# Deferred duplicate counting in the node stage, reordered node products, and filler matmuls before the lookup tiles

A Trainium2 kernel in raw Bass, reviewed for correctness before it was run.

## The reference

~~~python
import numpy as np
import jax
import jax.numpy as jnp
def _softmax(x, axis=-1):
    return jax.nn.softmax(x, axis=axis)
def _gelu(x):
    return jax.nn.gelu(x, approximate=True)
def _silu(x):
    return jax.nn.silu(x)
def _sigmoid(x):
    return jax.nn.sigmoid(x)
def _layernorm(x, axis=-1, eps=1e-05):
    m = jnp.mean(x, axis=axis, keepdims=True)
    v = jnp.var(x, axis=axis, keepdims=True)
    return (x - m) / jnp.sqrt(v + eps)
def _scatter_add(tgt, idx, src, axis=0):
    return tgt.at[idx].add(src)
def _segment_sum(src, seg, n):
    return jax.ops.segment_sum(src, seg, n)
kernel_name = 'mk_gnn_ffn_d1_gnn_r8_9b30be'
def setup_inputs(seed: int=0):
    np.random.seed(seed)
    _w = jnp.asarray
    def _rec_inputs():
        import jax
        import jax.numpy as jnp
        _gk = jax.random.key(seed)
        x = -6.415e-05 + 1 * jax.random.normal(jax.random.fold_in(_gk, 1), (1250, 512), jnp.float32)
        _s = jax.random.randint(jax.random.fold_in(_gk, 2), (10000,), 0, 1250, jnp.int32)
        _d = jax.random.randint(jax.random.fold_in(_gk, 3), (10000,), 0, 1250, jnp.int32)
        _loop = jnp.arange(1250, dtype=jnp.int32)
        src = jnp.concatenate([_s, _d, _loop])
        dst = jnp.concatenate([_d, _s, _loop])
        _o = jnp.argsort(dst, stable=True)
        src = src[_o]
        dst = dst[_o]
        edge_attr_64 = 0.000279952 + 1.00013 * jax.random.normal(jax.random.fold_in(_gk, 11), (21250, 64), jnp.float32)
        return (x, src, dst, edge_attr_64)
    x, src, dst, edge_attr_64 = _rec_inputs()
    def _L0_gnn_setup():
        import jax, jax.numpy as jnp
        import numpy as np
        N_NODES = 2500
        N_EDGES = 40000
        HIDDEN = 512
        EDGE_DIM = 64
        LN_EPS = 1e-05
        def mish(x):
            return x * jnp.tanh(jax.nn.softplus(x))
        key = jax.random.key(seed)
        ks = jax.random.split(key, 8)
        s = lambda fan_in: 1.0 / np.sqrt(fan_in)
        return {'x': jax.random.normal(ks[0], (N_NODES, HIDDEN), dtype=jnp.float32), 'edge_index': jax.random.randint(ks[1], (2, N_EDGES), 0, N_NODES, dtype=jnp.int64), 'edge_attr': jax.random.normal(ks[2], (N_EDGES, EDGE_DIM), dtype=jnp.float32), 'W1': jax.random.normal(ks[3], (2 * HIDDEN + EDGE_DIM, HIDDEN), dtype=jnp.float32) * s(2 * HIDDEN + EDGE_DIM), 'b1': jnp.zeros((HIDDEN,), dtype=jnp.float32), 'W2': jax.random.normal(ks[4], (HIDDEN, HIDDEN), dtype=jnp.float32) * s(HIDDEN), 'b2': jnp.zeros((HIDDEN,), dtype=jnp.float32), 'W3': jax.random.normal(ks[5], (2 * HIDDEN, HIDDEN), dtype=jnp.float32) * s(2 * HIDDEN), 'b3': jnp.zeros((HIDDEN,), dtype=jnp.float32), 'W4': jax.random.normal(ks[6], (HIDDEN, HIDDEN), dtype=jnp.float32) * s(HIDDEN), 'b4': jnp.zeros((HIDDEN,), dtype=jnp.float32), 'gamma': jnp.ones((HIDDEN,), dtype=jnp.float32), 'beta': jnp.zeros((HIDDEN,), dtype=jnp.float32)}
    _L0_gnn_all = _L0_gnn_setup()
    _L0_gnn_in = {k: v for k, v in _L0_gnn_all.items() if k in ('W1', 'b1', 'W2', 'b2', 'W3', 'b3', 'W4', 'b4', 'gamma', 'beta')}
    del _L0_gnn_all
    def _L0_ffn_setup():
        import jax, jax.numpy as jnp
        import numpy as np
        from jax import lax
        N_HEADS = 8
        D_KEYS = 128
        HALF = D_KEYS // 2
        N_KEYS = 256
        TOP_K = 8
        D_MODEL = 512
        def _forward(queries, Wq, bq, keys, w_down, w_up):
            N, T, D = queries.shape
            x = queries.reshape(-1, D)
            q = (x @ Wq + bq).reshape(-1, N_HEADS, D_KEYS)
            q1, q2 = (q[..., :HALF], q[..., HALF:])
            s1 = jnp.einsum('bhc,hnc->bhn', q1, keys[:, 0])
            s2 = jnp.einsum('bhc,hnc->bhn', q2, keys[:, 1])
            s1t, i1 = lax.top_k(s1, TOP_K)
            s2t, i2 = lax.top_k(s2, TOP_K)
            all_scores = (s1t[..., :, None] + s2t[..., None, :]).reshape(-1, N_HEADS, TOP_K * TOP_K)
            all_idx = (i1[..., :, None] * N_KEYS + i2[..., None, :]).reshape(-1, N_HEADS, TOP_K * TOP_K)
            scores, best = lax.top_k(all_scores, TOP_K)
            indices = jnp.take_along_axis(all_idx, best, axis=-1)
            w_d = w_down[indices]
            w_u = w_up[indices]
            inner = jnp.einsum('bd,bhkd->bhk', x, w_d)
            vals = jax.nn.relu(inner) * jax.nn.softmax(scores, axis=-1)
            out = jnp.einsum('bhk,bhkd->bd', vals, w_u)
            return out.reshape(N, T, D)
        key = jax.random.key(seed)
        ks = jax.random.split(key, 6)
        N, T = (2, 1024)
        queries = jax.random.normal(ks[0], (N, T, D_MODEL), dtype=jnp.float32)
        Wq = jax.random.normal(ks[1], (D_MODEL, N_HEADS * D_KEYS), dtype=jnp.float32) / np.sqrt(D_MODEL)
        bq = jnp.zeros((N_HEADS * D_KEYS,), dtype=jnp.float32)
        bound = 1.0 / np.sqrt(HALF)
        keys = jax.random.uniform(ks[2], (N_HEADS, 2, N_KEYS, HALF), dtype=jnp.float32, minval=-bound, maxval=bound)
        w_down = jax.random.normal(ks[3], (N_KEYS * N_KEYS, D_MODEL), dtype=jnp.float32) * 0.02
        w_up = jax.random.normal(ks[4], (N_KEYS * N_KEYS, D_MODEL), dtype=jnp.float32) * 0.02
        return {'queries': queries, 'Wq': Wq, 'bq': bq, 'keys': keys, 'w_down': w_down, 'w_up': w_up}
    _L0_ffn_all = _L0_ffn_setup()
    _L0_ffn_in = {k: v for k, v in _L0_ffn_all.items() if k in ('Wq', 'bq', 'keys', 'w_down', 'w_up')}
    del _L0_ffn_all
    return {'x': x, 'src': src, 'dst': dst, 'edge_attr_64': edge_attr_64, 'L0_gnn_W1': _L0_gnn_in['W1'], 'L0_gnn_b1': _L0_gnn_in['b1'], 'L0_gnn_W2': _L0_gnn_in['W2'], 'L0_gnn_b2': _L0_gnn_in['b2'], 'L0_gnn_W3': _L0_gnn_in['W3'], 'L0_gnn_b3': _L0_gnn_in['b3'], 'L0_gnn_W4': _L0_gnn_in['W4'], 'L0_gnn_b4': _L0_gnn_in['b4'], 'L0_gnn_gamma': _L0_gnn_in['gamma'], 'L0_gnn_beta': _L0_gnn_in['beta'], 'L0_ffn_Wq': _L0_ffn_in['Wq'], 'L0_ffn_bq': _L0_ffn_in['bq'], 'L0_ffn_keys': _L0_ffn_in['keys'], 'L0_ffn_w_down': _L0_ffn_in['w_down'], 'L0_ffn_w_up': _L0_ffn_in['w_up']}
def reference(x, src, dst, edge_attr_64, L0_gnn_W1, L0_gnn_b1, L0_gnn_W2, L0_gnn_b2, L0_gnn_W3, L0_gnn_b3, L0_gnn_W4, L0_gnn_b4, L0_gnn_gamma, L0_gnn_beta, L0_ffn_Wq, L0_ffn_bq, L0_ffn_keys, L0_ffn_w_down, L0_ffn_w_up):
    import jax
    import jax.numpy as jnp
    def _L0_gnn_ref(x, edge_index, edge_attr, W1, b1, W2, b2, W3, b3, W4, b4, gamma, beta):
        import jax, jax.numpy as jnp
        import numpy as np
        N_NODES = 2500
        N_EDGES = 40000
        HIDDEN = 512
        EDGE_DIM = 64
        LN_EPS = 1e-05
        def mish(x):
            return x * jnp.tanh(jax.nn.softplus(x))
        src, dst = (edge_index[0], edge_index[1])
        edge_feat = jnp.concatenate([x[src], x[dst], edge_attr], axis=-1)
        h = mish(edge_feat @ W1 + b1)
        messages = mish(h @ W2 + b2)
        agg = jax.ops.segment_sum(messages, dst, num_segments=x.shape[0])
        u = mish(jnp.concatenate([x, agg], axis=-1) @ W3 + b3)
        out = u @ W4 + b4
        y = x + out
        mu = jnp.mean(y, axis=-1, keepdims=True)
        var = jnp.mean(jnp.square(y - mu), axis=-1, keepdims=True)
        return (y - mu) * jax.lax.rsqrt(var + LN_EPS) * gamma + beta
    def _L0_ffn_ref(queries, Wq, bq, keys, w_down, w_up):
        import jax, jax.numpy as jnp
        import numpy as np
        from jax import lax
        N_HEADS = 8
        D_KEYS = 128
        HALF = D_KEYS // 2
        N_KEYS = 256
        TOP_K = 8
        D_MODEL = 512
        def _forward(queries, Wq, bq, keys, w_down, w_up):
            N, T, D = queries.shape
            x = queries.reshape(-1, D)
            q = (x @ Wq + bq).reshape(-1, N_HEADS, D_KEYS)
            q1, q2 = (q[..., :HALF], q[..., HALF:])
            s1 = jnp.einsum('bhc,hnc->bhn', q1, keys[:, 0])
            s2 = jnp.einsum('bhc,hnc->bhn', q2, keys[:, 1])
            s1t, i1 = lax.top_k(s1, TOP_K)
            s2t, i2 = lax.top_k(s2, TOP_K)
            all_scores = (s1t[..., :, None] + s2t[..., None, :]).reshape(-1, N_HEADS, TOP_K * TOP_K)
            all_idx = (i1[..., :, None] * N_KEYS + i2[..., None, :]).reshape(-1, N_HEADS, TOP_K * TOP_K)
            scores, best = lax.top_k(all_scores, TOP_K)
            indices = jnp.take_along_axis(all_idx, best, axis=-1)
            w_d = w_down[indices]
            w_u = w_up[indices]
            inner = jnp.einsum('bd,bhkd->bhk', x, w_d)
            vals = jax.nn.relu(inner) * jax.nn.softmax(scores, axis=-1)
            out = jnp.einsum('bhk,bhkd->bd', vals, w_u)
            return out.reshape(N, T, D)
        return _forward(queries, Wq, bq, keys, w_down, w_up)
    edge_index = jnp.stack([src, dst])
    x = x + _L0_gnn_ref(_layernorm(x, axis=-1), edge_index, edge_attr_64, L0_gnn_W1, L0_gnn_b1, L0_gnn_W2, L0_gnn_b2, L0_gnn_W3, L0_gnn_b3, L0_gnn_W4, L0_gnn_b4, L0_gnn_gamma, L0_gnn_beta)
    x = x + _L0_ffn_ref(_layernorm(x, axis=-1)[None], L0_ffn_Wq, L0_ffn_bq, L0_ffn_keys, L0_ffn_w_down, L0_ffn_w_up)[0]
    return x
_drawn_inputs = setup_inputs
def setup_inputs(seed=0):
    import zlib
    import numpy as np
    out = dict(_drawn_inputs(seed))
    spreads = {'L0_gnn_b1': (0.0, 0.1),
     'L0_gnn_b2': (0.0, 0.1),
     'L0_gnn_b3': (0.0, 0.494),
     'L0_gnn_b4': (0.0, 0.377),
     'L0_gnn_gamma': (1.0, 0.2),
     'L0_gnn_beta': (0.0, 0.1),
     'L0_ffn_bq': (0.0, 0.8)}
    factors = {'L0_ffn_Wq': 8.0, 'L0_ffn_keys': 8.0, 'L0_ffn_w_down': 8.0, 'L0_ffn_w_up': 8.0}
    for name, (base, spread) in spreads.items():
        noise = np.random.default_rng([zlib.crc32(name.encode()), seed]).standard_normal(out[name].shape)
        drawn = base * np.exp(spread * noise) if base else spread * noise
        out[name] = jnp.asarray(drawn.astype(out[name].dtype))
    for name, factor in factors.items():
        out[name] = (out[name] * factor).astype(out[name].dtype)
    return out
~~~

## The kernel before

This version passed the check below.

Parts that the change does not touch are left out, as marked.

~~~python
import concourse.bass as bass
from concourse import mybir
from contextlib import ExitStack
def gnn_peer_kernel(nc, x, src_cols, dst_cols, dst_row, ea_t, W1, b1, W2, b2, W3, b3, W4, b4,
                    gamma, beta, Wq, bq_cols, keys_t, w_du, out):
    f32 = mybir.dt.float32
    i32, u32 = mybir.dt.int32, mybir.dt.uint32
    ALU = mybir.AluOpType
    ACT = mybir.ActivationFunctionType
    AX = mybir.AxisListType.X
    NODES, D = x.shape
    EC, EDGES = ea_t.shape
    R = src_cols.shape[0]
    NT = NODES // R
    ET = EDGES // R
    KC = D // 128
    HEADS, TOPK = 8, 8
    HALF = keys_t.shape[0] // 2
    NKEYS = keys_t.shape[1] // HEADS
    PICKS = HEADS * TOPK
    CPT = ET // NT
    EPS = 1e-5
    LN2 = 0.6931471805599453
    ACT_TABLES = "natural_log_exp_and_others"
    UMAX = 1e9
    WIDE = 33546
    DSLOTS = 8
    RING = 24
    assert NT * R == NODES and ET * R == EDGES and CPT * NT == ET and NT % 2 == 0
    ctx = ExitStack()
    with ctx:
        def sb(name, shape, dt=f32):
            return ctx.enter_context(nc.sbuf_tensor(name, shape, dt))
        def sem(name):
            return ctx.enter_context(nc.semaphore(name))
        def sems(name, n):
            return [sem(f"{name}{k}") for k in range(n)]
        def static(i):
            return isinstance(i, int)
        def need(eng, s, value):
# ... lines 41 to 46 left out
        P_d = nc.dram_tensor("P_d", (NODES, D), f32, kind="Internal").ap()
        Q_d = nc.dram_tensor("Q_d", (NODES, D), f32, kind="Internal").ap()
        xn_d = nc.dram_tensor("xn_d", (NODES, D), f32, kind="Internal").ap()
        agg_d = [nc.dram_tensor(f"agg{k}_d", (NODES + R, D), f32, kind="Internal").ap() for k in range(2)]
# ... lines 51 to 76 left out
        banks = [ctx.enter_context(nc.psum_tensor(f"bank{k}", [128, 512], f32)) for k in range(8)]
        w3a, w4 = w1a[:, 0:KC, :], w1a[:, KC:2 * KC, :]
        def carve(at, rows, *dims):
# ... lines 80 to 83 left out
            if len(dims) == 2:
                v = v.rearrange("p (a b) -> p a b", a=dims[0])
            elif len(dims) == 3:
                v = v.rearrange("p (a b c) -> p a b c", a=dims[0], b=dims[1])
            return v, at + n
        c_in, c_w1, c_w3, c_cst, c_cst2 = sem("c_in"), sem("c_w1"), sem("c_w3"), sem("c_cst"), sem("c_cst2")
        passed = sem("passed")
        c_idx, c_wlate = sem("c_idx"), sem("c_wlate")
        n_x, n_row = sems("n_x", 2), sems("n_row", 2)
        n_stat, n_mv, n_lv, n_rs, n_xn = (sem(n) for n in ("n_stat", "n_mv", "n_lv", "n_rs", "n_xn"))
        n_T, n_xt, n_mm, n_ev, n_evp = (sem(n) for n in ("n_T", "n_xt", "n_mm", "n_ev", "n_evp"))
        n_dc, n_dup, n_dd, n_m, n_sx = (sem(n) for n in ("n_dc", "n_dup", "n_dd", "n_m", "n_sx"))
        n_cs, n_any, n_sh = sem("n_cs"), sem("n_any"), sem("n_sh")
        n_st, n_sto, n_zero = sems("n_st", 2), sems("n_sto", 2), sem("n_zero")
        at = 0
        xt, at = carve(at, R, 2, D)
        xn, at = carve(at, R, 2, D)
        xnT, at = carve(at, 128, 2, KC, 128)
        pq, at = carve(at, R, 2, 2, D)
        zero, at = carve(at, R, D)
        rows0, at = carve(at, 128, 2, CPT * R)
        rows0 = rows0.bitcast(i32)
        st, at = carve(at, R, 2, 6)
        mv, at = carve(at, R, 2, 2)
        lv, at = carve(at, R, 2, 2)
        dc, at = carve(at, R, CPT)
        dd, at = carve(at, R, CPT)
        mm, at = carve(at, R, CPT)
        hit, at = carve(at, R, 4, R)
        assert at <= WIDE
        def rows_of(table, t):
            return table[bass.ds(t * R, R), :]
        with nc.Block() as block:
            @block.sync
            def _(sp):
                def load_x(c, i):
                    need(sp, n_xn, c + 2 * i - 1)
                    sp.dma_start(xt[:, c % 2, :], rows_of(x, c + 2 * i)).then_inc(n_x[c % 2], 16)
                def load_row(c, i):
                    need(sp, n_dup, (c + 2 * i - 1) * CPT)
                    sp.dma_start(rows0[:, c % 2, :],
                                 dst_row[0:1, bass.ds((c + 2 * i) * (CPT * R), CPT * R)]
                                 .to_broadcast([128, CPT * R])).then_inc(n_row[c % 2], 16)
                load_x(0, 0)
                for m in range(2):
                    sp.dma_start(w1a[:, m * KC:(m + 1) * KC, :],
                                 W1[m * D:(m + 1) * D, :].rearrange("(k p) n -> p k n", p=128)).then_inc(c_w1, 16)
                    if m == 0:
                        load_x(1, 0)
                for dst_, src_ in ((srcc, src_cols), (dsti, dst_cols)):
                    sp.dma_start(dst_[:, :], src_).then_inc(c_idx, 16)
                load_row(0, 0)
                load_row(1, 0)
                def step(c, i):
                    if not static(i):
                        load_x(c, i)
                        load_row(c, i)
                    t = c - 2
                    if t >= 0:
                        sp.wait_ge(n_ev, t + 2 * i + 1)
                        sp.wait_ge(n_evp, t + 2 * i + 1)
# ... lines 145 to 154 left out
            def _(pool):
                pool.memset(ident[:, :], 0.0).then_inc(c_cst, 1)
                pool.memset(before[:, :], 1.0).then_inc(c_cst, 1)
                pool.wait_ge(c_cst, 2)
                pool.affine_select(out=ident[:, :], in_=ident[:, :], compare_op=ALU.not_equal, fill=1.0,
# ... lines 160 to 162 left out
                pool.iota(dummy[:, :], [[0, 1]], base=NODES, channel_multiplier=1,
                          allow_small_or_imprecise_dtypes=True).then_inc(c_cst, 1)
                pool.iota(iota8[:, :], [[1, TOPK]], base=0, channel_multiplier=0,
                          allow_small_or_imprecise_dtypes=True).then_inc(c_cst, 1)
                pool.memset(eps[:, :], EPS).then_inc(c_cst, 1)
                pool.memset(ln2[:, :], LN2).then_inc(c_cst, 1)
# ... lines 169 to 171 left out
            def _(act):
# ... lines 173 to 183 left out
                def step(c, i):
# ... lines 185 to 191 left out
                    if t >= 0:
                        act.wait_ge(n_mm, t + 2 * i + 1)
                        need(act, n_st[t % 2], 32 * (t // 2 + i))
                        act.activation(pq[:, t % 2, 0, :], banks[2 + 2 * (t % 2)][0:R, :], ACT.Copy).then_inc(n_evp, 1)
                    if c < NT or not static(i):
                        act.wait_ge(n_T, c + 2 * i + 1)
                        need(act, n_mm, c + 2 * i - 1)
                        act.activation(xnT[:, c % 2, :, 0:R],
                                       banks[c % 2][:, :].rearrange("p (k r) -> p k r", k=KC)[:, :, 0:R],
                                       ACT.Copy).then_inc(n_xt, 1)
                        act.wait_ge(n_xn, c + 2 * i + 1)
# ... lines 203 to 209 left out
                step(NT, 0)
                step(NT + 1, 0)
                act.wait_ge(n_zero, 16 * 2 * (NT + 1))
                act.wait_ge(n_sto[0], 16 * NT // 2)
                act.wait_ge(n_sto[1], 16 * NT // 2)
                act.wait_ge(c_cst2, 16 * 3)
            @block.vector
            def _(dve):
                dve.wait_ge(c_cst, 10)
                def step(c, i):
                    n, s = c + 2 * i, c % 2
                    if c < NT or not static(i):
                        dve.wait_ge(n_x[s], 16 * (c // 2 + i + 1))
                        dve.bn_stats(st[:, s, :], xt[:, s, :]).then_inc(n_stat, 1)
                        wait_alone(dve, n_stat, n + 1)
                        dve.bn_aggr(mv[:, s, :], st[:, s, :]).then_inc(n_mv, 1)
                    t = c - 2
                    if t >= 0:
                        if t == 0:
                            dve.wait_ge(c_in, 16)
                        dve.wait_ge(n_mm, t + 2 * i + 1)
                        need(dve, n_st[t % 2], 32 * (t // 2 + i))
                        dve.tensor_tensor(pq[:, t % 2, 1, :], banks[3 + 2 * (t % 2)][0:R, :], b1b[0:R, :],
                                          ALU.add).then_inc(n_ev, 1)
                    if c < NT or not static(i):
                        dve.wait_ge(n_rs, n + 1)
                        need(dve, n_T, n - 1)
                        need(dve, n_sto[s], 16 * (c // 2 + i))
                        dve.tensor_scalar(xn[:, s, :], xt[:, s, :], mv[:, s, 0:1], lv[:, s, 1:2],
                                          ALU.subtract, ALU.mult).then_inc(n_xn, 1)
                        if c == 0:
                            dve.wait_ge(c_idx, 32)
                            dve.tensor_copy(dstf[:, :], dsti[:, :]).then_inc(n_sx, 1)
                            dve.wait_ge(n_sx, 1)
                        dve.tensor_copy(dc[:, :], dstf[:, bass.ds(n * CPT, CPT)]).then_inc(n_dc, 1)
                        dve.wait_ge(n_dc, n + 1)
                        dve.wait_ge(n_row[s], 16 * (c // 2 + i + 1))
                        for k in range(CPT):
                            need(dve, n_dup, n * CPT + k - 3)
                            dve.scalar_tensor_tensor(
                                hit[:, k % 4, :], rows0[0:R, s, k * R:(k + 1) * R], dc[:, k:k + 1], before[0:R, 0:R],
                                ALU.is_equal, ALU.mult, accum_out=cnt[:, bass.ds(n * CPT + k, 1)]).then_inc(n_dup, 1)
                        dve.tensor_scalar(dd[:, :], dc[:, :], -1.0, dummy[:, 0:1], ALU.mult, ALU.add).then_inc(n_dd, 1)
                        dve.wait_ge(n_dup, (n + 1) * CPT)
                        dve.wait_ge(n_dd, n + 1)
                        dve.scalar_tensor_tensor(mm[:, :], cnt[:, bass.ds(n * CPT, CPT)], 0.0, dd[:, :], ALU.is_gt, ALU.mult).then_inc(n_m, 1)
                        dve.wait_ge(n_m, n + 1)
                        dve.tensor_tensor(sidx[:, bass.ds(n * CPT, CPT)], mm[:, :], dc[:, :], ALU.add)\
                           .then_inc(n_sx, 1)
                step(0, 0)
                step(1, 0)
                with dve.Fori(0, (NT - 2) // 2) as i:
                    step(2, i)
                    step(3, i)
                step(NT, 0)
                dve.wait_ge(n_dup, ET)
                dve.tensor_reduce(cnts[:, :], cnt[:, :], AX, ALU.add).then_inc(n_cs, 1)
                step(NT + 1, 0)
                dve.wait_ge(n_any, 1)
                dve.tensor_scalar(shared[:, :], banks[0][0:1, 0:1], 1.0, None, ALU.min).then_inc(n_sh, 1)
                dve.wait_ge(n_sh, 1)
            @block.tensor
            def _(pe):
                pe.wait_ge(c_cst, 10)
                def step(c, i):
                    if c < NT or not static(i):
                        n = c + 2 * i
                        pe.wait_ge(n_xn, n + 1)
                        need(pe, n_xt, n - 1)
                        for k in range(KC):
                            last = pe.transpose(banks[c % 2][:, 128 * k:128 * k + R],
                                                xn[:, c % 2, 128 * k:128 * (k + 1)], ident[0:R, 0:R])
                        last.then_inc(n_T, 1)
                    t = c - 1
                    if t >= 0:
                        pe.wait_ge(n_xt, t + 2 * i + 1)
                        need(pe, n_ev, t + 2 * i - 1)
                        need(pe, n_evp, t + 2 * i - 1)
                        for m in range(2):
                            for k in range(KC):
                                last = pe.matmul(banks[2 + 2 * (t % 2) + m][0:R, :], xnT[:, t % 2, k, 0:R],
                                                 w1a[:, m * KC + k, :],
                                                 start=(k == 0), stop=(k == KC - 1))
# ... lines 293 to 301 left out
                pe.wait_ge(n_xt, NT)
                pe.matmul(banks[0][:, 0:1], ones[:, :], cnts[:, :], start=True, stop=True).then_inc(n_any, 1)
        LAG = 4
        PASSES = ET + LAG
        FIRST, LAST = 12, ET - 2
        assert (LAST - FIRST) % 4 == 0
        e_ea, e_row, e_gat = sems("e_ea", 2), sems("e_row", 2), sems("e_gat", 4)
        e_E, e_T, e_W2, e_S = (sem(n) for n in ("e_E", "e_T", "e_W2", "e_S"))
        e_a1, e_pre, e_x2, e_sel = (sem(n) for n in ("e_a1", "e_pre", "e_x2", "e_sel"))
        e_u, e_c, e_v, e_ln, e_r, e_h = (sem(n) for n in ("e_u", "e_c", "e_v", "e_ln", "e_r", "e_h"))
        e_hT, e_ms, e_ix, e_sc, e_sci = sem("e_hT"), sem("e_ms"), sem("e_ix"), sems("e_sc", 2), sem("e_sci")
        e_dcol = sem("e_dcol")
        at = 0
        G, at = carve(at, R, 4, 2, D)
        X, at = carve(at, R, 4, 2 * D)
        U, at = carve(at, R, 2, 2 * D)
        V, at = carve(at, R, 2, 2 * D)
        H, at = carve(at, R, 4, 2 * D)
        hT, at = carve(at, 128, 2, KC, 128)
        sel, at = carve(at, R, 2, R)
        ea, at = carve(at, EC, 2, 2 * R)
        rowb, at = carve(at, 128, 2, 2 * R)
        rowb = rowb.bitcast(i32)
        gix, at = carve(at, R, 4, 2)
        gix = gix.bitcast(i32)
        six, at = carve(at, R, 4, 1)
        six = six.bitcast(i32)
        dcol, at = carve(at, R, 2, 1)
        msum = H[:, 2:4].rearrange("p s (a n) -> p (s a) n", a=2)
        assert at <= WIDE
        Eb, Tb, Wb, Sb = banks[0:2], banks[2:4], banks[4:6], banks[6:8]
        def in_range(c, i, lo=0, hi=ET):
            return not static(i) or lo <= c < hi
        def span(c, i):
            if not static(i):
                return 0, 2 * D
            return (0 if c < ET else D), (2 * D if c >= LAG else D)
        def run(eng, step, first=0, last=ET + 9):
            for n in range(first, FIRST):
                step(n, 0)
            with eng.Fori(0, (LAST - FIRST) // 4) as i:
                for c in range(FIRST, FIRST + 4):
                    step(c, i)
            for n in range(LAST, last):
                step(n, 0)
        def edges(plain):
            HS = 4 if plain else 2
            with nc.Block() as block:
                @block.sync
                def _(sp):
                    def load(g, j):
                        if g < ET // 2:
                            need(sp, e_E, 2 * (g + 2 * j) - 2)
                            sp.dma_start(ea[:, g % 2, :], ea_t[:, bass.ds((g + 2 * j) * (2 * R), 2 * R)])\
                              .then_inc(e_ea[g % 2], 16)
                        q = -1 if plain else g - 3
                        if q >= 0:
                            need(sp, e_sel, 2 * (q + 2 * j) - 2)
                            sp.dma_start(rowb[:, q % 2, :],
                                         dst_row[0:1, bass.ds((q + 2 * j) * (2 * R), 2 * R)].to_broadcast([128, 2 * R]))\
                              .then_inc(e_row[q % 2], 16)
                    for g in range(5):
                        load(g, 0)
                    for dst_, src_ in ((w3x[:, :, :], W3[0:D, :]), (w3a, W3[D:2 * D, :]), (w4, W4), (wq[:, :, :], Wq)):
                        sp.dma_start(dst_, src_.rearrange("(k p) n -> p k n", p=128)).then_inc(c_wlate, 16)
                    sp.dma_start(keys[:, :], keys_t).then_inc(c_wlate, 16)
                    sp.dma_start(bqc[:, :], bq_cols).then_inc(c_wlate, 16)
                    for dst_, v in ((b3b, b3), (b4b, b4), (gab, gamma), (beb, beta)):
                        sp.dma_start(dst_[:, :], v.rearrange("(a n) -> a n", a=1).to_broadcast([128, D]))\
                          .then_inc(c_wlate, 16)
                    with sp.Fori(0, (ET // 2 - 5) // 2) as j:
                        load(5, j)
                        load(6, j)
# ... lines 375 to 377 left out
                def _(pool):
                    def step(c, i):
                        if in_range(c + 2, i):
                            t, k = c + 2, (c + 2) % 4
                            need(pool, e_gat[k], 32 * (t // 4 + i))
                            wait_alone(pool, e_pre, t + 4 * i - 3)
                            pool.tensor_copy(gix[:, k, 0:1], srcc[:, bass.ds(t + 4 * i, 1)]).then_inc(e_ix, 1)
                            pool.tensor_copy(gix[:, k, 1:2], dsti[:, bass.ds(t + 4 * i, 1)]).then_inc(e_ix, 1)
                            wait_alone(pool, e_ix, 2 * (t + 4 * i) + 2)
                            for m, table in enumerate((P_d, Q_d)):
                                pool.indirect_dma_start(
                                    out=G[:, k, m, :], out_offset=None, in_=table,
                                    in_offset=bass.IndirectOffsetOnAxis(ap=gix[:, k, m:m + 1], axis=0),
                                    bounds_check=NODES - 1, oob_is_err=True).then_inc(e_gat[k], 16)
                        back = 8 if plain else 9
                        if in_range(c - back, i):
                            t, k = c - back, (c - back) % 4
                            wait_alone(pool, e_sc[t % 2], 16 * (t // 2 + 2 * i))
                            pool.tensor_copy(six[:, k, :], sidx[:, bass.ds(t + 4 * i, 1)]).then_inc(e_sci, 1)
                            pool.wait_ge(e_sci, t + 4 * i + 1)
                            if plain:
# ... lines 399 to 407 left out
                    for k in range(2):
                        pool.wait_ge(e_sc[k], 16 * (ET // 2))
                @block.scalar
                def _(act):
                    act.preload_act_table_set(ACT_TABLES)
                    def step(c, i):
# ... lines 414 to 420 left out
                        if in_range(c - 2, i, 0, PASSES):
# ... lines 422 to 425 left out
                            if in_range(p - LAG, i):
                                act.wait_ge(e_x2, n - 1 - LAG)
                            act.activation(U[:, p % 2, lo:hi], X[:, p % 4, lo:hi], ACT.Exp).then_inc(e_u, 1)
                        if in_range(c - 3, i, 0, PASSES):
                            act.wait_ge(e_ln, n - 2)
                            act.activation(v, v, ACT.Exp, bias=ln2[0:R, :], scale=-1.0).then_inc(e_r, 1)
                        if in_range(c - 2, i, 0, PASSES):
# ... lines 433 to 435 left out
                            need(act, e_h, n - 3)
                            act.activation(V[:, p % 2, lo:hi], U[:, p % 2, lo:hi], ACT.Square).then_inc(e_v, 1)
                        if in_range(c - 4, i):
                            t = c - 4
# ... lines 440 to 451 left out
                def _(dve):
                    def step(c, i):
                        n = c + 4 * i
                        if in_range(c - 6, i):
                            t = c - 6
                            dve.wait_ge(e_W2, n - 5)
                            dve.tensor_tensor(X[:, (t + LAG) % 4, D:2 * D], Wb[t % 2][0:R, :], b2b[0:R, :],
                                              ALU.add).then_inc(e_x2, 1)
                        if in_range(c - 1, i):
                            t = c - 1
                            k = t % 4
                            dve.wait_ge(e_E, n)
                            dve.wait_ge(e_gat[k], 32 * (t // 4 + i + 1))
                            dve.tensor_tensor(X[:, k, 0:D], Eb[t % 2][0:R, :], G[:, k, 0, :], ALU.add).then_inc(e_a1, 1)
                            dve.wait_ge(e_a1, n)
                            dve.tensor_tensor(X[:, k, 0:D], X[:, k, 0:D], G[:, k, 1, :], ALU.add).then_inc(e_pre, 1)
                        if not plain and in_range(c - 7, i):
                            t = c - 7
                            dve.wait_ge(e_row[(t // 2) % 2], 16 * (t // 4 + i + 1))
                            dve.tensor_copy(dcol[:, t % 2, :], dstf[:, bass.ds(t + 4 * i, 1)]).then_inc(e_dcol, 1)
                            dve.wait_ge(e_dcol, n - 6)
                            need(dve, e_S, n - 8)
                            dve.tensor_scalar(sel[:, t % 2, :], rowb[0:R, (t // 2) % 2, (t % 2) * R:(t % 2 + 1) * R],
                                              dcol[:, t % 2, :], None, ALU.is_equal).then_inc(e_sel, 1)
                        if in_range(c - 2, i, 0, PASSES):
                            p = c - 2
                            lo, hi = span(p, i)
                            u = U[:, p % 2, lo:hi]
                            dve.wait_ge(e_u, n - 1)
                            dve.tensor_scalar(u, u, UMAX, 1.0, ALU.min, ALU.add).then_inc(e_c, 1)
                        if in_range(c - 3, i, 0, PASSES):
                            p = c - 3
# ... lines 484 to 490 left out
                            dve.scalar_tensor_tensor(H[:, p % HS, lo:hi], V[:, p % 2, lo:hi], 1.0, X[:, p % 4, lo:hi],
                                                     ALU.subtract, ALU.mult, reverse0=True).then_inc(e_h, 1)
                    run(dve, step)
                @block.tensor
                def _(pe):
                    def step(c, i):
# ... lines 497 to 505 left out
                        if not plain and in_range(c - 8, i):
# ... lines 507 to 510 left out
                            pe.matmul(Sb[t % 2][0:R, :], sel[:, t % 2, :], H[:, t % HS, D:2 * D],
                                      start=True, stop=True).then_inc(e_S, 1)
                        if in_range(c, i):
                            g = (c // 2) % 2
                            pe.wait_ge(e_ea[g], 16 * (c // 4 + i + 1))
                            need(pe, e_pre, n - 1)
                            pe.matmul(Eb[c % 2][0:R, :], ea[:, g, (c % 2) * R:(c % 2 + 1) * R], w1c[:, :],
                                      start=True, stop=True).then_inc(e_E, 1)
                        if in_range(c - 5, i):
                            t = c - 5
# ... lines 521 to 546 left out
        MU = A[:, 1, :]
# ... lines 548 to 588 left out
        FIN = 11
# ... lines 590 to 604 left out
        with nc.Block() as block:
# ... lines 606 to 630 left out
            def _(pool):
                def tile(s, i, look, node):
                    t = 2 * i + s
                    wait_alone(pool, f_idx, t + 1)
                    for j in range(PICKS):
# ... lines 636 to 638 left out
                        pool.indirect_dma_start(
                            out=ring[k], out_offset=None, in_=w_du,
                            in_offset=bass.IndirectOffsetOnAxis(ap=idx[:, s, j:j + 1], axis=0),
                            bounds_check=NKEYS * NKEYS - 1, oob_is_err=True).then_inc(f_w[k], 16)
                run_tiles(pool, tile)
            @block.scalar
            def _(act):
                act.preload_act_table_set(ACT_TABLES)
                act.wait_ge(c_wlate, 160)
                def node_xn(u):
                    act.wait_ge(m_Tx, u + 1)
                    need(act, m_3, u)
                    act.activation(xnT3[:, :, 0:R], by_chunk(banks[3]), ACT.Copy).then_inc(m_xT, 1)
                def node_agg(u):
                    act.wait_ge(m_T, u + 1)
                    need(act, m_4, u)
                    act.activation(aT[:, :, 0:R], by_chunk(banks[2]), ACT.Copy).then_inc(m_aT, 1)
                def node_exp(u):
                    act.wait_ge(m_x, u + 1)
# ... lines 658 to 665 left out
                def node_h(u):
                    act.wait_ge(m_T2, u + 1)
                    act.wait_ge(m_3, u + 1)
                    act.activation(aT[:, :, 0:R], by_chunk(banks[2]), ACT.Copy).then_inc(m_hT, 1)
                def node_norm(u, m):
                    act.wait_ge(m_mv, 2 * u + m + 1)
# ... lines 672 to 680 left out
                def transposed(tq):
                    act.wait_ge(f_T, tq + 1)
                    act.activation(xqT[:, :, 0:R], by_chunk(banks[4]), ACT.Copy).then_inc(f_xT, 1)
                def keep_xf(tq, s):
                    act.wait_ge(m_xf, tq + 1)
# ... lines 686 to 748 left out
            def _(dve):
                def node_sum(u):
                    dve.wait_ge(m_in, 32 * (u + 1))
                    dve.tensor_tensor(A[:, 0, :], A[:, 0, :], A[:, 1, :], ALU.add).then_inc(m_ag, 1)
                def node_x(u):
                    dve.wait_ge(m_3, u + 1)
                    need(dve, m_T2, u)
                    dve.tensor_tensor(MX, banks[3][0:R, :], b3b[0:R, :], ALU.add).then_inc(m_x, 1)
                def node_clamp(u):
                    dve.wait_ge(m_u, u + 1)
                    dve.tensor_scalar(MU, MU, UMAX, 1.0, ALU.min, ALU.add).then_inc(m_c, 1)
                def node_mish(u):
                    dve.wait_ge(m_r, u + 1)
                    dve.scalar_tensor_tensor(MX, MU, 1.0, MX, ALU.subtract, ALU.mult, reverse0=True).then_inc(m_h, 1)
                def node_y(u):
                    dve.wait_ge(m_in2, 32 * (u + 1))
                    dve.wait_ge(m_4, u + 1)
                    need(dve, f_xr, u)
                    dve.tensor_tensor(x2n, banks[3][0:R, :], XN[:, 0, :], ALU.add).then_inc(m_y1, 1)
                    dve.wait_ge(m_y1, u + 1)
                    dve.tensor_tensor(x2n, x2n, b4b[0:R, :], ALU.add).then_inc(m_y, 1)
                    dve.wait_ge(m_y, u + 1)
                    dve.bn_stats(sty, x2n).then_inc(m_s, 1)
                    wait_alone(dve, m_s, 2 * u + 1)
                    dve.bn_aggr(mvy, sty).then_inc(m_mv, 1)
                def node_x2(u):
                    dve.wait_ge(m_rs, 2 * u + 1)
                    dve.tensor_scalar(x2n, x2n, mvy[:, 0:1], lvy[:, 1:2], ALU.subtract, ALU.mult).then_inc(m_ch, 1)
                    for k, other in enumerate((gab[0:R, :], beb[0:R, :], XN[:, 1, :])):
                        dve.wait_ge(m_ch, 4 * u + 1 + k)
                        dve.tensor_tensor(x2n, x2n, other, ALU.add if k else ALU.mult).then_inc(m_ch, 1)
                    dve.wait_ge(m_ch, 4 * u + 4)
                    dve.bn_stats(sty, x2n).then_inc(m_s, 1)
                    wait_alone(dve, m_s, 2 * u + 2)
                    dve.bn_aggr(mvy, sty).then_inc(m_mv, 1)
                def node_xf(u):
                    dve.wait_ge(m_rs, 2 * u + 2)
                    need(dve, f_T, u)
                    need(dve, f_xc, u)
                    dve.tensor_scalar(xfn, x2n, mvy[:, 0:1], lvy[:, 1:2], ALU.subtract, ALU.mult).then_inc(m_xf, 1)
                def node_rest(u):
                    for part in (node_x, node_clamp, node_mish, node_y, node_x2, node_xf):
# ... lines 791 to 805 left out
                def finish(tq, s):
# ... lines 807 to 830 left out
                    dve.scalar_tensor_tensor(idx[:, s, :], hi_f.rearrange("p h k -> p (h k)"), float(NKEYS),
                                             lo_f.rearrange("p h k -> p (h k)"), ALU.mult, ALU.add).then_inc(f_idx, 1)
                    dve.wait_ge(f_e, tq + 1)
                    link(dve.tensor_reduce(es, ex, AX, ALU.add))
# ... lines 835 to 839 left out
                NODE_PARTS = (node_sum, node_x, node_clamp, node_mish, node_y, None, node_x2, node_xf)
                def output(t, s):
                    dve.wait_ge(f_xr, t + 1)
                    dve.wait_ge(f_pe, (t + 1) * PICKS)
                    dve.tensor_tensor(xr[:, s, :], banks[s][0:R, :], xr[:, s, :], ALU.add).then_inc(f_o, 1)
                dve.wait_ge(c_wlate, 160)
                node_sum(0)
# ... lines 847 to 853 left out
                def tile(s, i, look, node):
# ... lines 855 to 857 left out
                    for h in range(HEADS):
# ... lines 859 to 868 left out
                        dve.scalar_tensor_tensor(vals[:, h % 2, :], inner[:, h % 2, :], 0.0, prob[:, s, h, :],
                                                 ALU.max, ALU.mult).then_inc(f_val, 1)
                        if look and 1 <= h <= 4:
                            look_up_head(t + 1, 2 * h - 2)
                            look_up_head(t + 1, 2 * h - 1)
                        if node and h != 5:
                            NODE_PARTS[h](t + 2)
                        if h == 1 and (not static(t) or t > 0):
                            output(t - 1, 1 - s)
                        if look and h == 5:
# ... lines 879 to 882 left out
            def _(pe):
                def transposes(bank, rows):
                    for k in range(KC):
                        last = pe.transpose(bank[:, 128 * k:128 * k + R], rows[:, 128 * k:128 * (k + 1)],
                                            ident[0:R, 0:R])
                    return last
                def products(bank, cols, w, first=True, last=True):
                    for k in range(KC):
                        product = pe.matmul(bank[0:R, :], cols[:, k, 0:R], w[:, k, :],
                                            start=(first and k == 0), stop=(last and k == KC - 1))
                    return product
                def node_Tx(u):
                    pe.wait_ge(m_in2, 32 * (u + 1))
                    need(pe, m_y1, u)
                    transposes(banks[3], XN[:, 0, :]).then_inc(m_Tx, 1)
                def node_T(u):
                    pe.wait_ge(m_ag, u + 1)
                    need(pe, m_hT, u)
                    transposes(banks[2], A[:, 0, :]).then_inc(m_T, 1)
                def node_w3x(u):
                    pe.wait_ge(m_xT, u + 1)
                    products(banks[3], xnT3, w3x, last=False)
                def node_w3(u):
                    pe.wait_ge(m_aT, u + 1)
                    products(banks[3], aT, w3a, first=False).then_inc(m_3, 1)
                def node_T2(u):
                    pe.wait_ge(m_h, u + 1)
                    transposes(banks[2], MX).then_inc(m_T2, 1)
                def node_w4(u):
                    pe.wait_ge(m_hT, u + 1)
                    pe.wait_ge(m_x, u + 1)
                    products(banks[3], aT, w4).then_inc(m_4, 1)
                def node_all(u):
                    for part in (node_Tx, node_w3x, node_T, node_w3, node_T2, node_w4):
                        part(u)
                def transposed(tq):
                    pe.wait_ge(m_xf, tq + 1)
                    need(pe, f_qs, tq * HEADS)
                    transposes(banks[4], xfn).then_inc(f_T, 1)
                def queries(tq, h):
                    q = tq * HEADS + h
                    pe.wait_ge(f_xT, tq + 1)
                    need(pe, f_qs, q - 1)
                    for k in range(KC):
                        last = pe.matmul(q_bank[h % 2][:, 0:R], wq[:, k, 128 * h:128 * (h + 1)], xqT[:, k, 0:R],
                                         start=(k == 0), stop=(k == KC - 1))
                    last.then_inc(f_q, 1)
                def scores(tq, h):
                    q = tq * HEADS + h
                    pe.wait_ge(f_qs, q + 1)
                    need(pe, f_top, q - 1)
                    for a in range(2):
                        half = slice(HALF * a, HALF * (a + 1))
                        if a:
                            pe.wait_ge(f_s, 2 * q + 1)
                        pe.matmul(s_bank[h % 2][0:R, NKEYS * a:NKEYS * (a + 1)], qh[half, h % 2, 0:R],
                                         keys[half, NKEYS * h:NKEYS * (h + 1)], start=True, stop=True).then_inc(f_s, 1)
                pe.wait_ge(c_wlate, 160)
                node_all(0)
                transposed(0)
                queries(0, 0)
                for h in range(HEADS):
                    if h + 1 < HEADS:
                        queries(0, h + 1)
                    scores(0, h)
                node_all(1)
                def tile(s, i, look, node):
                    t = 2 * i + s
                    for h in range(1, HEADS + 1):
                        if look and h == 1:
                            transposed(t + 1)
                        if node and h == 1:
                            node_Tx(t + 2)
                            node_T(t + 2)
                        if node and h == 4:
                            node_T2(t + 2)
                        if look and h <= 4:
                            for part in (queries, scores):
                                part(t + 1, 2 * h - 2)
                                part(t + 1, 2 * h - 1)
                        if node and h == 1:
                            node_w3x(t + 2)
                            node_w3(t + 2)
                        if node and h == 4:
                            node_w4(t + 2)
                        for k in range(TOPK):
                            j = (h - 1) * TOPK + k
                            pe.wait_ge(f_dg, t * PICKS + j + 1)
                            if j == 0:
                                need(pe, f_o, t - 1)
                            pe.matmul(banks[s][0:R, :], dg[:, j % DSLOTS, 0:R], ring[j % RING][:, D:2 * D],
                                      start=(j == 0), stop=(j == PICKS - 1)).then_inc(f_pe, 1)
                run_tiles(pe, tile)
def kernel(**inputs):
    import numpy as np
    import concourse.bacc as bacc
    from concourse import mybir as mb
# ... lines 980 to 999 left out
    for name, v in laid.items():
        v = np.ascontiguousarray(v)
        arrays[f"in_{name}"] = v
        args.append(nc.dram_tensor(f"in_{name}", v.shape, mb.dt.from_np(v.dtype), kind="ExternalInput").ap())
    out = nc.dram_tensor("out_0", a["x"].shape, mb.dt.float32, kind="ExternalOutput").ap()
# ... lines 1005 to 1008 left out
~~~

## The change

The node stage computes layer-normed rows and, per tile, marks edges whose destination repeats within a group. The change runs that marking one step late on the Vector engine. In the last stage the prologue issues the aggregate transposes before the first W3 products, so ScalarE's copy of the first transposes overlaps with them. Short runs of discarded matmuls into an idle PSUM bank keep the Tensor engine's clock up between dependent prologue parts.

~~~diff
--- before.py
+++ after.py
@@ -110,8 +110,10 @@
         dd, at = carve(at, R, CPT)
         mm, at = carve(at, R, CPT)
         hit, at = carve(at, R, 4, R)
         assert at <= WIDE
+        def in_range(c, i, lo=0, hi=ET):
+            return not static(i) or lo <= c < hi
         def rows_of(table, t):
             return table[bass.ds(t * R, R), :]
         with nc.Block() as block:
             @block.sync
@@ -236,27 +238,30 @@
                         need(dve, n_T, n - 1)
                         need(dve, n_sto[s], 16 * (c // 2 + i))
                         dve.tensor_scalar(xn[:, s, :], xt[:, s, :], mv[:, s, 0:1], lv[:, s, 1:2],
                                           ALU.subtract, ALU.mult).then_inc(n_xn, 1)
-                        if c == 0:
-                            dve.wait_ge(c_idx, 32)
-                            dve.tensor_copy(dstf[:, :], dsti[:, :]).then_inc(n_sx, 1)
-                            dve.wait_ge(n_sx, 1)
-                        dve.tensor_copy(dc[:, :], dstf[:, bass.ds(n * CPT, CPT)]).then_inc(n_dc, 1)
-                        dve.wait_ge(n_dc, n + 1)
-                        dve.wait_ge(n_row[s], 16 * (c // 2 + i + 1))
+                    if c == 1:
+                        dve.wait_ge(c_idx, 32)
+                        dve.tensor_copy(dstf[:, :], dsti[:, :]).then_inc(n_sx, 1)
+                        dve.wait_ge(n_sx, 1)
+                    if in_range(c - 1, i, 0, NT):
+                        m, t = n - 1, c - 1
+                        dve.tensor_copy(dc[:, :], dstf[:, bass.ds(m * CPT, CPT)]).then_inc(n_dc, 1)
+                        dve.wait_ge(n_dc, m + 1)
+                        dve.wait_ge(n_row[t % 2], 16 * (t // 2 + i + 1))
                         for k in range(CPT):
-                            need(dve, n_dup, n * CPT + k - 3)
+                            need(dve, n_dup, m * CPT + k - 3)
                             dve.scalar_tensor_tensor(
-                                hit[:, k % 4, :], rows0[0:R, s, k * R:(k + 1) * R], dc[:, k:k + 1], before[0:R, 0:R],
-                                ALU.is_equal, ALU.mult, accum_out=cnt[:, bass.ds(n * CPT + k, 1)]).then_inc(n_dup, 1)
+                                hit[:, k % 4, :], rows0[0:R, t % 2, k * R:(k + 1) * R], dc[:, k:k + 1],
+                                before[0:R, 0:R], ALU.is_equal, ALU.mult,
+                                accum_out=cnt[:, bass.ds(m * CPT + k, 1)]).then_inc(n_dup, 1)
                         dve.tensor_scalar(dd[:, :], dc[:, :], -1.0, dummy[:, 0:1], ALU.mult, ALU.add).then_inc(n_dd, 1)
-                        dve.wait_ge(n_dup, (n + 1) * CPT)
-                        dve.wait_ge(n_dd, n + 1)
-                        dve.scalar_tensor_tensor(mm[:, :], cnt[:, bass.ds(n * CPT, CPT)], 0.0, dd[:, :], ALU.is_gt, ALU.mult).then_inc(n_m, 1)
-                        dve.wait_ge(n_m, n + 1)
-                        dve.tensor_tensor(sidx[:, bass.ds(n * CPT, CPT)], mm[:, :], dc[:, :], ALU.add)\
-                           .then_inc(n_sx, 1)
+                        dve.wait_ge(n_dup, (m + 1) * CPT)
+                        dve.wait_ge(n_dd, m + 1)
+                        dve.scalar_tensor_tensor(mm[:, :], cnt[:, bass.ds(m * CPT, CPT)], 0.0, dd[:, :],
+                                                 ALU.is_gt, ALU.mult).then_inc(n_m, 1)
+                        dve.wait_ge(n_m, m + 1)
+                        dve.tensor_tensor(sidx[:, bass.ds(m * CPT, CPT)], mm[:, :], dc[:, :], ALU.add).then_inc(n_sx, 1)
                 step(0, 0)
                 step(1, 0)
                 with dve.Fori(0, (NT - 2) // 2) as i:
                     step(2, i)
@@ -329,10 +334,8 @@
         dcol, at = carve(at, R, 2, 1)
         msum = H[:, 2:4].rearrange("p s (a n) -> p (s a) n", a=2)
         assert at <= WIDE
         Eb, Tb, Wb, Sb = banks[0:2], banks[2:4], banks[4:6], banks[6:8]
-        def in_range(c, i, lo=0, hi=ET):
-            return not static(i) or lo <= c < hi
         def span(c, i):
             if not static(i):
                 return 0, 2 * D
             return (0 if c < ET else D), (2 * D if c >= LAG else D)
@@ -912,9 +915,9 @@
                     pe.wait_ge(m_hT, u + 1)
                     pe.wait_ge(m_x, u + 1)
                     products(banks[3], aT, w4).then_inc(m_4, 1)
                 def node_all(u):
-                    for part in (node_Tx, node_w3x, node_T, node_w3, node_T2, node_w4):
+                    for part in (node_Tx, node_T, node_w3x, node_w3, node_T2, node_w4):
                         part(u)
                 def transposed(tq):
                     pe.wait_ge(m_xf, tq + 1)
                     need(pe, f_qs, tq * HEADS)
@@ -936,17 +939,23 @@
                         if a:
                             pe.wait_ge(f_s, 2 * q + 1)
                         pe.matmul(s_bank[h % 2][0:R, NKEYS * a:NKEYS * (a + 1)], qh[half, h % 2, 0:R],
                                          keys[half, NKEYS * h:NKEYS * (h + 1)], start=True, stop=True).then_inc(f_s, 1)
+                def keep_clock(n):
+                    for _ in range(n):
+                        pe.matmul(banks[1][:, :], ident[:, :], w3x[:, 0, :], start=True, stop=True)
                 pe.wait_ge(c_wlate, 160)
+                keep_clock(4)
                 node_all(0)
+                keep_clock(8)
                 transposed(0)
                 queries(0, 0)
                 for h in range(HEADS):
                     if h + 1 < HEADS:
                         queries(0, h + 1)
                     scores(0, h)
                 node_all(1)
+                keep_clock(8)
                 def tile(s, i, look, node):
                     t = 2 * i + s
                     for h in range(1, HEADS + 1):
                         if look and h == 1:
~~~

## The check

The check is the build for the chip, then a run in the instruction-level simulator with its race detector on. The run must end, and the outputs must be finite and agree with the reference within bounds. The ways it can end:

A. it passes
B. a data race: two accesses to the same memory (SBUF, PSUM or DRAM) that nothing orders, a PSUM bank conflict among them
C. a semaphore race: a wait that different increments can meet, or an increment or clear that is not ordered with a wait and can change what the wait sees
D. deadlock or hang: instructions wait on each other for ever, whether the build finds the cycle, the simulator stops, or the run times out
E. NaN or inf turns up in an output or on the way
F. wrong values: finite, but they differ from the reference by more than the check allows
G. a read of memory that was never written or still holds another tile's data, or an access out of bounds
H. the build refuses the kernel: no space, an operand or instruction that the hardware rules do not allow, or a check of the builder such as low-precision accumulation
I. the chip stops the program with an error

## The review, before the run

The shapes are consistent with R = 125, NT = 10, ET = 170 and CPT = 17.

**Trips of the deferred block.** `in_range(c - 1, i, 0, NT)` skips c = 0. It runs m = 0 at `step(1, 0)`, m = 1+2i and 2+2i in the loop (i = 0..3), m = 9 at `step(NT, 0)`, and nothing at NT+1. That is ten tiles and 170 increments of `n_dup`. `dve.wait_ge(n_dup, ET)` follows `step(NT, 0)`, so the reduction of `cnt` sees every column.

**Row buffers.** At c = 2 the wait is `n_row[1]` ≥ 16(i+1), and tile 1+2i is load i+1 of that parity. At c = 3 it is `n_row[0]` ≥ 16(i+2), for tile 2+2i. At c = 10 it is 80, the fifth odd load. SP refills a slot only after `n_dup` reaches (c+2i-1)·CPT, which means tile c+2i-2 is finished. That bound is still exact.

**Deadlock.** SP's row load for tile c now waits on Vector step c-1 instead of c-2. That step needs x tile c-1 and row tile c-2, both issued earlier in SP's queue, the matmul of tile c-3 and old stores. There is no cycle. The PE count over `cnts` still follows the reduction, whose step needs no later PE work.

**dstf.** The copy moved to c == 1, ahead of its first reader. It is still the first `n_sx` increment, and it is followed by `dve.wait_ge(n_sx, 1)`.

**hit, dd, mm.** `need(dve, n_dup, m * CPT + k - 3)` covers reuse of the four `hit` slots within a tile. The full `n_dup` wait covers reuse across tiles. `dd` is covered by `n_m`. Rewriting `mm` comes after the wait on `n_dc`, a later Vector completion than the old reader.

**dc, the place that deserves the least trust.** The single `dc` buffer is rewritten while the previous `sidx` add may still be reading it. Nothing waits for that add's `n_sx`. In steps 2 to 9 the Vector engine passes `wait_alone(dve, n_stat, n + 1)` in between, and `bn_stats` is queued after the add.

Step NT has no `bn_stats`. Between the add for m = 8 and the copy for m = 9 there are only waits on `n_mm` and `n_st`, plus an unwaited add into `pq`. Neither wait depends on that `sidx` add. Only Vector queue order protects this write-after-read. An in-order engine reads the old operands first, so values are safe. A detector that demands completion even for a same-engine write-after-read would report it. Same-engine read-after-write does need a wait (the Trainium skill, "VectorE: DVE Perf Modes"), and every such pair here has one.

**Node order.** `node_T` before `node_w3x` matches the order inside `tile`. It needs `m_ag` from `node_sum(u)`, which does not depend on this tile's W3 products. Banks 2 and 3 keep their guards, `need(pe, m_hT, u)` and `need(pe, m_y1, u)`. The accumulation group in bank 3 is now uninterrupted.

**Filler matmuls.** They read `ident` and `w3x` after `c_wlate` reaches 160 (ten loads of 16). They write the 128×512 fp32 of bank 1, exactly one bank. In this stage bank 1 is the odd-tile output. Its first use has `start=(j == 0)`, so the filler is overwritten. The Vector engine reads it only after `f_pe` counts that the filler does not touch. The previous user was the edge stage, in an earlier block.

Repeated unsignalled writes to one bank rely on PE order, as accumulation already does. The Trainium skill, "TensorE: Matmul & The Clock Gate", says matmuls start and complete in program order. The bank choice for queries and scores is not shown. The wait on `f_qs` in `transposed` suggests banks 4 to 7.

**Rest.** Moving `in_range` earlier is sound, since `static` and `ET` already exist. Dynamic offsets peak at m = 8 in the loop and 9 afterwards, within `ET` columns. The numerics of the real path are unchanged.

A 61%, B 29%, C 2%, D 3%, E 1%, F 2%, G 1%, H 1%, I 0%.

Forecast: A.

## The result

The version failed with a data race.

~~~text
RaceCondition: Single-core race (core 0)
WRITE(wide) without proper synchronization with prior op READ(wide) which is DVE instruction #228, but this WRITE is only synchronized with DVE instructions through #227.
Prior Instruction I-679 : DVE TensorTensor out=[dt.int32@sidx_set:R[DVE_tmp_680][[170, 125], [1, 17]]] in=[dt.float32@wide_set+9936:[[33546, 125], [1, 17]], dt.float32@wide_set+9902:[[33546, 125], [1, 17]]] op=AluOpType.add  update:S[n_sx]++1
Current Instruction I-687 : DVE TensorCopy out=[dt.float32@wide_set+9902:[[33546, 125], [1, 17]]] in=[dt.float32@dstf_set+153:[[170, 125], [1, 17]]]  update:S[n_dc]++1
~~~

## The repair

A later version passed the same check. Against the failing version:

~~~diff
--- before.py
+++ after.py
@@ -239,18 +239,19 @@
                         need(dve, n_sto[s], 16 * (c // 2 + i))
                         dve.tensor_scalar(xn[:, s, :], xt[:, s, :], mv[:, s, 0:1], lv[:, s, 1:2],
                                           ALU.subtract, ALU.mult).then_inc(n_xn, 1)
                     if c == 1:
                         dve.wait_ge(c_idx, 32)
                         dve.tensor_copy(dstf[:, :], dsti[:, :]).then_inc(n_sx, 1)
                         dve.wait_ge(n_sx, 1)
                     if in_range(c - 1, i, 0, NT):
                         m, t = n - 1, c - 1
+                        dve.wait_ge(n_sx, m + 1)
                         dve.tensor_copy(dc[:, :], dstf[:, bass.ds(m * CPT, CPT)]).then_inc(n_dc, 1)
                         dve.wait_ge(n_dc, m + 1)
                         dve.wait_ge(n_row[t % 2], 16 * (t // 2 + i + 1))
                         for k in range(CPT):
                             need(dve, n_dup, m * CPT + k - 3)
                             dve.scalar_tensor_tensor(
                                 hit[:, k % 4, :], rows0[0:R, t % 2, k * R:(k + 1) * R], dc[:, k:k + 1],
                                 before[0:R, 0:R], ALU.is_equal, ALU.mult,
                                 accum_out=cnt[:, bass.ds(m * CPT + k, 1)]).then_inc(n_dup, 1)
~~~

## Why

**The fault.** The change moved the duplicate-marking block one step late, to `if in_range(c - 1, i, 0, NT):`. Its last trip therefore falls in `step(NT, 0)`, and that step lacks the wait which until then had ordered reuse of `dc`.

There is one `dc` buffer. Each trip ends with `dve.tensor_tensor(sidx[:, bass.ds(m * CPT, CPT)], mm[:, :], dc[:, :], ALU.add).then_inc(n_sx, 1)`, which reads it. The next trip begins with `dve.tensor_copy(dc[:, :], dstf[:, bass.ds(m * CPT, CPT)]).then_inc(n_dc, 1)`, which overwrites it. No line of the block waits for the add.

In steps 2 to 9 the order came from elsewhere. `bn_stats` is queued after the previous add, and `wait_alone(dve, n_stat, n + 1)` comes before the next `dc` copy. Both sit under `if c < NT or not static(i):`, which is false at c = 10. The old version ran marking and `bn_stats` in the same steps, so every trip was fenced.

**How the message arises.** Carving gives `dc` offset 9902 and `mm` offset 9936, the two inputs in the message. The copy reads `dstf` from column 153 = 9 × 17, so it is m = 9, in `step(NT, 0)`.

Vector instructions before that step are:

- `step(0, 0)`: 3.
- `step(1, 0)`: 3, the `dstf` copy, and 21 for marking, so 25.
- The loop: 4 trips × 2 steps × 25 = 200.

The total is 228, so #228 is the add for m = 8, issued by `step(3, i)` on the last trip. #227 is the `mm` instruction, which `dve.wait_ge(n_m, m + 1)` had awaited.

Between the add and the copy, `step(NT, 0)` waits for `n_mm` ≥ 9 and `n_st[0]` ≥ 128, then issues the `pq` add unwaited. The matmuls of tile 8 follow from the normalised rows of tile 8, and the awaited stores belong to older `pq` contents. Neither depends on the add for m = 8. The known order therefore stops at #227, as the tool says.

**The repair.** It is one line, `dve.wait_ge(n_sx, m + 1)`, before the `dc` copy. `n_sx` gets 1 from the `dstf` copy and 1 from each `sidx` add. When tile m's copy is due, the count is 1 + m. At m = 9 the wait asks for 10, which is the `dstf` copy plus the adds of tiles 0 to 8.

The wait states the dependency itself, so it cures the missing order rather than hiding it. It adds no cycle, because every awaited increment is earlier in the same engine's code. For m = 0 the existing `dve.wait_ge(n_sx, 1)` already covers it. For m = 1 to 8 the `n_stat` wait does.

**Not involved.** The move of `in_range`, the new order in `node_all` and the `keep_clock` matmuls are untouched by the repair, and the version that keeps them passed. The later `mm` and `dd` rewrites were already ordered by the waits on `n_dc` and `n_m`.

**Not settled.** The failing run stopped at this report, so it does not show whether its outputs would have been right. Waiting only at m = 9 should also suffice; that is not run.

## On a chip

Nothing shown demonstrates harm on a chip. The Trainium skill, "PSUM — Partial Sum Buffer", calls the Vector queue strict FIFO, and the `pq` add stands between the reading add and the overwriting copy, so early overwriting looks unlikely. The skill's stale-data measurements in "VectorE: DVE Perf Modes" are of reads after writes, and it has no measurement of a write after an unawaited read such as this one.

## The review in hindsight

The review named the exact cause and still forecast A. It picked `dc` as the least trusted place, saw that "Step NT has no `bn_stats`", and worked out that "Neither wait depends on that `sidx` add." All of that matches the message.

It was also right that "Only Vector queue order protects this write-after-read." The step that went wrong is resting the verdict on "An in-order engine reads the old operands first, so values are safe." The check includes a race detector, so safe values did not answer the question. It left "A detector that demands completion even for a same-engine write-after-read would report it" undecided, and gave B only 29%.

The code offered evidence on that point. Nothing shown reads `hit`, and only the Vector engine writes it, yet the block holds `need(dve, n_dup, m * CPT + k - 3)` before each reuse of a slot. That is a wait on the engine's own completions to order its own rewrites, and it suggests that queue order alone is not accepted. The `dc` reuse at m = 9 was the one rewrite in the block that the review found with no such completion behind it.

The other suspicions were closed correctly. Trip counts, row buffers, node order and filler matmuls all survive in the version that passed.

## What to carry to other kernels

When work is delayed by one step, examine the drain step by itself: waits that belonged to the main step and ordered a buffer only by accident may be absent there. For every single-buffered scratch tile, find the awaited completion that covers its last reader before the next write, on the last trip as well as inside the loop. In this run the race detector did not accept Vector queue order for a Vector write after a Vector read, so put in an explicit drain, or wait on the reader's own semaphore or on a later Vector completion, with the count worked out from every increment.
